# A change to a kernel

A Trainium2 kernel in raw Bass. Each change is traced through the code before it is run; then its result is given, and at the end why.

## The inputs

From the reference program:

~~~python
kernel_name = 'mk_gnn_preln_d1_gnn_r8_f757e2'
_drawn_inputs = setup_inputs
def setup_inputs(seed: int=0):
    np.random.seed(seed)
    _w = jnp.asarray
    def _rec_inputs():
        import jax
        import jax.numpy as jnp
        _gk = jax.random.key(seed)
        x = -0.0005121 + 1.001 * jax.random.normal(jax.random.fold_in(_gk, 1), (6250, 64), jnp.float32)
        src = jax.random.randint(jax.random.fold_in(_gk, 2), (200000,), 0, 6250, jnp.int32)
        dst = jax.random.randint(jax.random.fold_in(_gk, 3), (200000,), 0, 6250, jnp.int32)
        _o = jnp.argsort(dst, stable=True)
        src = src[_o]
        dst = dst[_o]
        node_vec = jax.random.uniform(jax.random.fold_in(_gk, 12), (6250,), jnp.float32, 0.0, 0.999957)
        return (x, src, dst, node_vec)
    x, src, dst, node_vec = _rec_inputs()
    def _L0_gnn_setup():
        import jax, jax.numpy as jnp
        import numpy as np
        N_NODES = 6250
        N_EDGES = 50000
        D_IN = 64
        D_OUT = 64
        G_HID = 128
        F_HID = 64
        HEADS = 4
        NEG_SLOPE = 0.2
        def _lrelu(v):
            return jnp.where(v >= 0, v, NEG_SLOPE * v)
        key = jax.random.key(seed)
        ks = jax.random.split(key, 8)
        x = jax.random.normal(ks[0], (N_NODES, D_IN), dtype=jnp.float32)
        edge_index = jax.random.randint(ks[1], (2, N_EDGES), 0, N_NODES, dtype=jnp.int64)
        pos = jax.random.uniform(ks[2], (N_NODES,), dtype=jnp.float32)
        s = 0.05
        gate_w1 = jax.random.normal(ks[3], (HEADS, F_HID, 2 * D_IN), dtype=jnp.float32) * s
        gate_w2 = jax.random.normal(ks[4], (HEADS, 1, F_HID), dtype=jnp.float32) * s
        msg_w1 = jax.random.normal(ks[5], (HEADS, G_HID, 2 * D_IN), dtype=jnp.float32) * s
        msg_w2 = jax.random.normal(ks[6], (HEADS, D_OUT, G_HID), dtype=jnp.float32) * s
        return {'x': x, 'edge_index': edge_index, 'pos': pos, 'gate_w1': gate_w1, 'gate_w2': gate_w2, 'msg_w1': msg_w1, 'msg_w2': msg_w2}
    _L0_gnn_all = _L0_gnn_setup()
    _L0_gnn_in = {k: v for k, v in _L0_gnn_all.items() if k in ('gate_w1', 'gate_w2', 'msg_w1', 'msg_w2')}
    del _L0_gnn_all
    return {'x': x, 'src': src, 'dst': dst, 'node_vec': node_vec, 'L0_gnn_gate_w1': _L0_gnn_in['gate_w1'], 'L0_gnn_gate_w2': _L0_gnn_in['gate_w2'], 'L0_gnn_msg_w1': _L0_gnn_in['msg_w1'], 'L0_gnn_msg_w2': _L0_gnn_in['msg_w2']}
def setup_inputs(seed=0):
    import zlib
    import numpy as np
    out = dict(_drawn_inputs(seed))
    spreads = {}
    factors = {}
    for name, (base, spread) in spreads.items():
        noise = np.random.default_rng([zlib.crc32(name.encode()), seed]).standard_normal(out[name].shape)
        drawn = base * np.exp(spread * noise) if base else spread * noise
        out[name] = jnp.asarray(drawn.astype(out[name].dtype))
    for name, factor in factors.items():
        out[name] = (out[name] * factor).astype(out[name].dtype)
    return out
~~~

## The kernel

This version passes the check below. Parts that the changes do not touch are left out, as marked.

~~~python
from contextlib import ExitStack
import concourse.bass as bass
from concourse import mybir
F32 = mybir.dt.float32
F16 = mybir.dt.float16
F32R = mybir.dt.float32r
BF16 = mybir.dt.bfloat16
I32 = mybir.dt.int32
ALU = mybir.AluOpType
ACT = mybir.ActivationFunctionType
AX = mybir.AxisListType
RMAX = bass.bass_isa.ReduceOp.max
P = 128
NEG_SLOPE = 0.2
EPS = 1e-5
GROUP = 256
TILES = GROUP // P
# ... lines 18 to 24 stand in the diff
    E = src.shape[0]
    HEADS, G_HID, _ = msg_w1.shape
    F_HID = gate_w1.shape[1]
    assert D == 64 and G_HID == P and F_HID == 64 and HEADS == 4
    BLOCKS = -(-N // P)
    LAST = N - (BLOCKS - 1) * P
# ... lines 31 to 39 stand in the diff
    GROUPS += -GROUPS % SLOTS
# ... lines 41 to 49 stand in the diff
    VALS = HEADS * D
# ... lines 51 to 59 stand in the diff
    place_d = nc.dram_tensor("place_d", [TC * P, P], BF16).ap()
    place_flat = place_d.rearrange("t p -> (t p)")
    node_d = nc.dram_tensor("node_d", [BUCKETS * P, HROW], F32).ap()
    with ExitStack() as ctx:
        def sb(name, shape, dt):
            return ctx.enter_context(nc.sbuf_tensor(name, shape, dt))
        def ps(name, shape, dt=F32):
            return ctx.enter_context(nc.psum_tensor(name, shape, dt))
        def sem(name):
            return ctx.enter_context(nc.semaphore(name))
        ident = sb("ident", [P, P], F32)
        ident_h = sb("ident_h", [P, P], F16)
# ... lines 72 to 77 stand in the diff
        iota_group = sb("iota_group", [P, GROUPS], F32)
        xs = sb("xs", [P, BLOCKS, D], F32)
# ... lines 80 to 84 left out
        w1 = sb("w1", [P, HID_CHUNKS, P], F32)
# ... lines 86 to 102 left out
        work = acc[:, :, :].rearrange("p b r -> p (b r)")[:, 0:8 * NJ].rearrange("p (k j) -> p k j", j=NJ)
        h32 = work[:, 6:8, :].rearrange("p k j -> p (k j)")[:, 0:BLOCKS * D].rearrange("p (b d) -> p b d", d=D)
        mask = sb("mask", [P, NJ], BF16)
        src_i, blk_i, rank_p, rank_t = (work[:, k, :].bitcast(I32) for k in range(4))
        cum, rank, picked = work[:, 4, :], work[:, 5, :], work[:, 6:8, :]
# ... lines 108 to 137 stand in the diff
        stage_addr = sb("stage_addr", [P, 2, BATCH], I32)
        skey = sb("skey", [P, T], I32)
        sdst = sb("sdst", [P, T], I32)
        splace = sb("splace", [P, T], F32)
        splace_b = sb("splace_b", [P, TC * P], BF16)
        place_t = sb("place_t", [P, TC, P], BF16)
# ... lines 144 to 160 left out
        empty = skey[:, 3 * BLOCKS * HEADS:(3 * HEADS + 1) * BLOCKS].bitcast(F32)
# ... lines 162 to 168 stand in the diff
        ps_w = [ps_a[c][:, 0, :].rearrange("p (a e) -> p a e", a=2) for c in range(PAIRS)]
        s_const = sem("s_const")
# ... lines 171 to 187 left out
        s_sign = sem("s_sign")
# ... lines 189 to 199 left out
        s_staged = sem("s_staged")
        s_seen = sem("s_seen")
        s_scat = [sem(f"s_scat{u}") for u in range(2)]
        s_latep = sem("s_latep")
        s_lstaged = sem("s_lstaged")
        s_late = [sem(f"s_late{u}") for u in range(2)]
        s_moved = sem("s_moved")
        s_summed = sem("s_summed")
        s_tally = sem("s_tally")
        s_skey = sem("s_skey")
        s_place = sem("s_place")
        s_pt = sem("s_pt")
        s_ptc = sem("s_ptc")
        s_pout = sem("s_pout")
# ... lines 214 to 234 left out
        s_clear = sem("s_clear")
# ... lines 236 to 242 stand in the diff
        def _(sp):
            sp.wait_ge(s_pre, 2)
            sp.dma_start(src_i[0:FULL, :], src[0:FULL * NJ].rearrange("(p j) -> p j", j=NJ)).then_inc(s_ein, 16)
            sp.dma_start(src_i[FULL:FULL + 1, 0:REST], src[FULL * NJ:E].rearrange("(p j) -> p j", p=1)).then_inc(s_ein, 16)
            sp.dma_start(dst_i[0:FULL, :], dst[0:FULL * NJ].rearrange("(p j) -> p j", j=NJ)).then_inc(s_ein, 16)
# ... lines 248 to 257 left out
            sp.dma_start(w1[:, 2:2 + HEADS, :], msg_w1.rearrange("h f e -> f h e")).then_inc(s_win, 16)
            for h in range(HEADS):
                sp.dma_start(w2[(h % 2) * D:(h % 2 + 1) * D, h // 2, :], msg_w2[h, :, :]).then_inc(s_win, 16)
            sp.dma_start(key_d, skey[:, :]).then_inc(s_pad, 16)
            sp.wait_ge(s_node, 1)
# ... lines 263 to 273 stand in the diff
                blk = sp.value_load(blk_row[0:1, bass.ds(g, 1)], min_val=0, max_val=BLOCKS)
                if not (isinstance(g, int) and g < SLOTS):
                    sp.wait_ge(s_x, g - SLOTS + 1)
                    sp.wait_ge(s_pick, g - SLOTS + 1)
                sp.dma_start(hblk[:, u, :], node_d[bass.ds(blk * P, P), 0:D]).then_inc(s_in[u], 16)
                sp.dma_start(place_bc[:, u, :],
                             place_flat[bass.ds(g * GROUP, GROUP)].rearrange("(o n) -> o n", o=1)
# ... lines 281 to 302 stand in the diff
            sp.dma_start(out[(BLOCKS - 1) * P:N, :], xc[0:LAST, BLOCKS - 1, :]).then_inc(s_out, 16)
            sp.wait_ge(s_out, 32)
        @block.gpsimd
        def _(pool):
            pool.memset(ident[:, :], 0.0).then_inc(s_const, 1)
# ... lines 308 to 312 left out
            pool.iota(iota_group[:, :], pattern=[[1, GROUPS]], base=0, channel_multiplier=0,
                      allow_small_or_imprecise_dtypes=True).then_inc(s_const, 1)
            pool.wait_ge(s_const, 5)
            pool.affine_select(out=ident[:, :], in_=ident[:, :], compare_op=ALU.not_equal, fill=1.0,
                               base=0, pattern=[[-1, P]], channel_multiplier=1).then_inc(s_const, 1)
# ... lines 318 to 335 stand in the diff
            def add_picked(b, u):
# ... lines 337 to 354 left out
            with pool.Fori(0, NJ_EARLY // (2 * BATCH)) as j:
                for u in range(2):
# ... lines 357 to 365 stand in the diff
            pool.wait_ge(s_place, 1)
            pool.wait_ge(s_nout, 16)
            def gather(g, i, u):
# ... lines 369 to 376 left out
                for t in range(TILES):
                    pool.indirect_dma_start(
                        out=rows[:, u, t, :], out_offset=None, in_=node_d,
                        in_offset=bass.IndirectOffsetOnAxis(ap=idx[:, u, t:t + 1], axis=0)).then_inc(s_rows[u], 16)
            def weigh(g, s):
                pool.wait_ge(s_wgt, g + 1)
                pool.tensor_tensor(vals[:, s, :, 0:VALS].rearrange("p t (h d) -> p t h d", d=D),
# ... lines 384 to 390 stand in the diff
                        if not first:
# ... lines 392 to 412 stand in the diff
            for h in range(HEADS):
# ... lines 414 to 428 stand in the diff
            signs(0, True)
# ... lines 430 to 460 left out
            def step(g, u, late, left=3, done=2):
                s = u % 2
                if done > 1:
                    high(g - 2, s)
                if left > 2:
                    copy_feat(g + 2, (u + 2) % 3)
                if left > 1:
                    relu(g + 1, 1 - s, 0)
                if done > 0:
                    exponentials(g - 1, 1 - s)
                if left > 1:
                    relu(g + 1, 1 - s, 1)
                    relu(g + 1, 1 - s, 2)
                if late and done > 0:
                    leaving(g - 1, 1 - s)
                act.wait_ge(s_l2, g + 1)
                if not (isinstance(g, int) and g < 1):
                    act.wait_ge(s_beta, g)
                act.activation(scaled[:, :, :], ps_b[:, :, 0:VALS + HEADS], ACT.Copy,
                               scale=NEG_SLOPE).then_inc(s_scaled, 1)
            def run(begin, end, late):
                g = begin * SLOTS
                copy_feat(g, 0)
                copy_feat(g + 1, 1)
                for c in range(PAIRS):
                    relu(g, 0, c)
                for u in range(SLOTS):
                    step(g + u, u, late, done=u)
                with act.Fori(begin + 1, end - 1) as i:
                    for u in range(SLOTS):
                        step(i * SLOTS + u, u, late)
                for u in range(SLOTS):
                    step((end - 1) * SLOTS + u, u, late, left=SLOTS - u)
                if late:
                    leaving(end * SLOTS - 1, 1)
                high(end * SLOTS - 2, 0)
# ... lines 497 to 504 stand in the diff
            def link(ins):
                chain[0] += 1
                ins.then_inc(s_v, 1)
                dve.wait_ge(s_v, chain[0])
# ... lines 509 to 579 left out
            dve.tensor_tensor(w2_lo[:, :], w2t[:, :], w2_hi[:, :], ALU.subtract).then_inc(s_wcopy, 1)
# ... lines 581 to 625 stand in the diff
            dve.tensor_copy(blk_row[:, GROUPS // 2:GROUPS], ps_a_flat[1][:, 0:GROUPS // 2]).then_inc(s_blkrow, 1)
# ... lines 627 to 631 left out
            def early_places(b, u):
# ... lines 633 to 640 left out
                dve.tensor_tensor_scan(cums[u], ones_b[:, 0:NJ_EARLY], masks[u], cur[:, 0:1],
                                       ALU.mult, ALU.add).then_inc(s_cum, 1)
                dve.tensor_scalar(bucket[:, :], bucket[:, :], 1.0, None, ALU.add).then_inc(s_first, 1)
# ... lines 644 to 652 stand in the diff
            with dve.Fori(2, BUCKETS // 2) as b2:
                for u in range(2):
# ... lines 655 to 672 stand in the diff
                link(dve.tensor_scalar(rank_t[:, a:b], rank_i[:, a:b], 7, None, ALU.logical_shift_right))
                link(dve.scalar_tensor_tensor(rank_i[:, a:b], rank_p[:, a:b], float(T), rank_t[:, a:b],
                                              ALU.mult, ALU.add))
# ... lines 676 to 705 stand in the diff
                    dve.wait_ge(s_x, g - 1)
# ... lines 707 to 734 left out
            def low(g, s):
# ... lines 736 to 738 left out
                dve.tensor_tensor(vals_lo[:, s, :, :], vals[:, s, :, :], vals_hi[:, s, :, :].bitcast(F32),
                                  ALU.subtract).then_inc(s_vals, 1)
            def leaving(g, s):
                if not (isinstance(g, int) and g < 2):
                    dve.wait_ge(s_seg, g - 1)
# ... lines 744 to 753 stand in the diff
                    dve.wait_ge(s_weighed, g - 1)
# ... lines 755 to 767 stand in the diff
                    compare(g + 3, i + (u + 3) // SLOTS, (u + 3) % SLOTS)
                if done > 2:
                    add_up(g - 3, blk)
                if done > 1:
                    low(g - 2, s)
                if done > 0 and not late:
                    leaving(g - 1, 1 - s)
                if left > 1:
                    relu_low(g + 1, 1 - s, 0)
                if done > 0:
                    weights(g - 1, 1 - s, (u - 1) % SLOTS)
                    if late:
                        weigh(g - 1, 1 - s)
# ... lines 781 to 802 stand in the diff
                add_up(g - 2, blks[0])
                low(g - 1, 0)
                if not late:
                    leaving(g, 1)
                weights(g, 1, SLOTS - 1)
                if late:
                    weigh(g, 1)
# ... lines 810 to 819 stand in the diff
            sums = acc[:, 0:BLOCKS, VALS:VALS + HEADS]
# ... lines 821 to 837 left out
        def _(pe):
# ... lines 839 to 846 left out
            for k in range(2):
                last = pe.transpose(ps_x[:, 0, k * P:(k + 1) * P], w2[:, k, :], ident[:, :])
# ... lines 849 to 853 left out
            for k in range(2):
                last = pe.matmul(ps_b[:, 0, VALS:VALS + HEADS], w1[:, k, :],
# ... lines 856 to 875 stand in the diff
                pe.wait_ge(s_rows[u], (i + 1) * 32)
                if not (isinstance(g, int) and g < 1):
                    pe.wait_ge(s_feat, g)
                for part in range(2):
                    cols = slice(part * D, (part + 1) * D)
                    pe.matmul(ps_x[0:D, part, :], hblk[:, u, :].bitcast(F16)[:, cols], pick[:, u % 2, :], start=True, stop=True)
                    for t in range(TILES):
                        last = pe.matmul(ps_x[D:P, part, t * P:(t + 1) * P], rows[:, u, t, 0:D].bitcast(F16)[:, cols], ident_h[:, :],
# ... lines 884 to 935 left out
            def step(i, u, left=3, done=2):
                g = i * SLOTS + u
                if left > 2:
                    features(g + 2, i + (u + 2) // SLOTS, (u + 2) % SLOTS)
                if left > 1:
                    layer1(g + 1, (u + 1) % 3)
# ... lines 942 to 948 stand in the diff
                layer1(g, 0)
                for u in range(SLOTS):
                    step(begin, u, done=u)
# ... lines 952 to 969 stand in the diff
# ... lines 970 to 986 left out
~~~

## The check

Each version is built for the chip and then run in the instruction-level simulator with its race detector on. The run must end, and the outputs must be finite and agree with the reference within bounds. A version can fail by a data race, a semaphore race, a deadlock, NaN or inf, wrong values, a read of memory that it has not written, or a refusal by the build. The simulator fills memory that was never written with NaN and refuses most reads of bytes that still belong to an earlier tile.

## Change 1, to the kernel above

~~~diff
--- before.py
+++ after.py
@@ -18,7 +18,7 @@
 SLOTS = 6
 BATCH = 8
 LATE_BATCH = SLOTS
-LATE = 720
+NJ_EARLY = 608
 PAD_KEY = 255
 def gnn_preln_kernel(nc, x, src, dst, node_vec, gate_w1, gate_w2, msg_w1, msg_w2, out):
     N, D = x.shape
@@ -31,9 +31,7 @@
     BUCKETS = BLOCKS + 1
     NJ = -(-E // P)
     NJ += -NJ % (2 * BATCH)
-    LATE_BODIES = LATE // (2 * LATE_BATCH)
-    NJ_LATE = LATE_BODIES * 2 * LATE_BATCH
-    NJ_EARLY = NJ - NJ_LATE
+    NJ_LATE = NJ - NJ_EARLY
     FULL = E // NJ
     REST = E - FULL * NJ
     GROUPS = (P * NJ + BUCKETS * (GROUP - 1)) // GROUP
@@ -41,9 +39,12 @@
     BODIES = GROUPS // SLOTS
     T = GROUPS * TILES
     TC = -(-T // P)
-    EARLY_BODIES = LATE_BODIES + 1
-    T_EARLY = EARLY_BODIES * SLOTS * TILES
-    TC_EARLY = -(-T_EARLY // P)
+    RUN_1 = (P * NJ_EARLY - BUCKETS * (GROUP - 1)) // GROUP // SLOTS
+    COLS_1 = NJ_EARLY + (RUN_1 - 1) * 2 * LATE_BATCH
+    RUN_2 = RUN_1 + (NJ - COLS_1) // (2 * LATE_BATCH) + 1
+    COLS = (0, NJ_EARLY, COLS_1, NJ)
+    RUNS = (0, RUN_1, RUN_2, BODIES)
+    TILE = tuple(r * SLOTS * TILES for r in RUNS)
     SHARED = BUCKETS // 2
     HID_CHUNKS = (HEADS * F_HID + HEADS * G_HID) // P
     PAIRS = HID_CHUNKS // 2
@@ -51,9 +52,10 @@
     VROW = VALS + HEADS + 1
     VCOLS = VROW + VROW % 2
     HROW = D + 1
-    assert EARLY_BODIES * SLOTS <= (P * NJ_EARLY - BUCKETS * (GROUP - 1)) // GROUP
-    assert NJ_EARLY % (2 * BATCH) == 0 and NJ_EARLY // (2 * BATCH) > BUCKETS + 1
-    assert TC_EARLY <= 8 and TC - TC_EARLY + 1 <= 16 and 2 * BUCKETS <= P
+    assert (NJ - COLS_1) % (2 * LATE_BATCH) == 0
+    assert RUN_2 * SLOTS <= (P * COLS_1 - BUCKETS * (GROUP - 1)) // GROUP
+    assert NJ_EARLY % (2 * BATCH) == 0 and NJ_EARLY // (2 * BATCH) > BUCKETS // 2 + 1
+    assert 2 * BUCKETS <= P and all(-(-TILE[r + 1] // P) - TILE[r] // P <= 8 for r in range(3))
     assert FULL == P - 1 and BUCKETS <= F_HID and D * 2 == P
     key_d = nc.dram_tensor("key_d", [P, T], I32).ap()
     key_flat = key_d.rearrange("p (t o) -> (p t) o", o=1)
@@ -72,6 +74,7 @@
         ident_b = sb("ident_b", [P, P], BF16)
         before = sb("before", [P, P], F32)
         steps = sb("steps", [P, P], F32)
+        steps_3 = sb("steps_3", [P, P], F32)
         ones = sb("ones", [P, P], F32)
         iota_row = sb("iota_row", [P, P], F32)
         iota_col = sb("iota_col", [P, 1], F32)
@@ -108,30 +111,35 @@
         masks = [mask[:, 0:NJ_EARLY], work[:, 0, :].bitcast(BF16)[:, 0:NJ_EARLY]]
         cums = [work[:, k, 0:NJ_EARLY] for k in (4, 2)]
         moves = [work[:, k, 0:NJ_EARLY] for k in (1, 3)]
+        moves_2 = [work[:, k, NJ_EARLY:2 * NJ_EARLY] for k in (1, 3)]
+        moved_late = work[:, 1, 0:COLS_1 - NJ_EARLY]
         count_mask = work[:, 3, :].bitcast(BF16)[:, 0:NJ_LATE]
+        past_3 = work[:, 0, 0:GROUPS]
         dst_i = sb("dst_i", [P, NJ], I32)
         blk_b = sb("blk_b", [P, NJ], BF16)
         ones_b = sb("ones_b", [P, NJ], BF16)
         bias = sb("bias", [P, 1], F32)
-        sign_sum = sb("sign_sum", [P, 2, BUCKETS + 1], F32)
-        count = sb("count", [P, 2, BUCKETS], F32)
-        totals = sb("totals", [P, 4, BUCKETS], F32)
+        sign_sum = sb("sign_sum", [P, 3, BUCKETS + 1], F32)
+        count = sb("count", [P, 3, BUCKETS], F32)
         grp_i = sb("grp_i", [P, BUCKETS], I32)
-        full = sb("full", [P, BUCKETS], F32)
-        left = sb("left", [P, BUCKETS], F32)
-        left_at = sb("left_at", [P, BUCKETS], F32)
+        full = sb("full", [P, 2, BUCKETS], F32)
+        groups = sb("groups", [P, BUCKETS], F32)
+        at = sb("at", [P, 3, BUCKETS], F32)
         ends = sb("ends", [P, P], F32)
-        end_full, end_left = ends[:, 0:BUCKETS], ends[:, BUCKETS:2 * BUCKETS]
-        early_tab = sb("early_tab", [P, BUCKETS, 3], F32)
-        late_tab = sb("late_tab", [P, BUCKETS], F32)
+        ends_3 = sb("ends_3", [P, BUCKETS], F32)
+        w1_flat = w1[:, :, :].rearrange("p c e -> p (c e)")
+        totals = w1_flat[:, 0:6 * BUCKETS].rearrange("p (k b) -> p k b", b=BUCKETS)
+        early_tab = w1_flat[:, 6 * BUCKETS:11 * BUCKETS].rearrange("p (b k) -> p b k", k=5)
+        late_tab = w1_flat[:, 11 * BUCKETS:15 * BUCKETS].rearrange("p (b k) -> p b k", k=4)
         end_col = sb("end_col", [P, 1], F32)
+        end_col_3 = sb("end_col_3", [P, 1], F32)
         tmp_b = sb("tmp_b", [P, BUCKETS], F32)
         blk_row = sb("blk_row", [P, GROUPS], I32)
         bucket = sb("bucket", [P, 1], F32)
         bucket_l = sb("bucket_l", [P, 1], F32)
         bucket_c = sb("bucket_c", [P, 1], F32)
-        cur = sb("cur", [P, 3], F32)
-        cur_l = sb("cur_l", [P, 1], F32)
+        cur = sb("cur", [P, 5], F32)
+        cur_l = sb("cur_l", [P, 4], F32)
         sign_out = mask[:, :]
         rank_i = sb("rank_i", [P, NJ], I32)
         stage_key = sb("stage_key", [P, 2, BATCH], I32)
@@ -162,7 +170,8 @@
         ps_a = [ps(f"ps_a{c}", [P, 2, GROUP]) for c in range(PAIRS)]
         ps_x = ps("ps_x", [P, 2, GROUP])
         ps_b = ps("ps_b", [P, TILES, 512])
-        ps_s = ps("ps_s", [P, 512])[:, 0:VCOLS]
+        ps_s_bank = ps("ps_s", [P, 512])
+        ps_s = ps_s_bank[:, 0:VCOLS]
         ps_t = ps("ps_t", [P, 8, P], BF16)
         ps_pos = ps_b[:, 0, 0:64]
         ps_a_flat = [ps_a[c][:, :, :].rearrange("p a g -> p (a g)") for c in range(PAIRS)]
@@ -236,7 +245,7 @@
         s_final = sem("s_final")
         s_out = sem("s_out")
         block = ctx.enter_context(nc.Block())
-        N_CONST = 12
+        N_CONST = 14
         N_XIN = 4
         N_WIN = 6
         @block.sync
@@ -263,11 +272,13 @@
             sp.dma_start(node_d.rearrange("(b p) r -> p b r", p=P), node[:, :, :]).then_inc(s_nout, 16)
             for u in range(2):
                 sp.wait_ge(s_scat[u], 16 * NJ_EARLY // 2)
-            sp.dma_start(skey[:, 0:T_EARLY], key_d[:, 0:T_EARLY]).then_inc(s_skey, 16)
+            sp.dma_start(skey[:, 0:TILE[1]], key_d[:, 0:TILE[1]]).then_inc(s_skey, 16)
             sp.wait_ge(s_ptc, 1)
-            sp.dma_start(place_d[0:TC_EARLY * P, :].rearrange("(a t) p -> t a p", t=P),
-                         place_t[:, 0:TC_EARLY, :]).then_inc(s_pout, 16)
-            sp.wait_ge(s_pout, 16)
+            blocks = -(-TILE[1] // P)
+            sp.dma_start(place_d[0:blocks * P, :].rearrange("(a t) p -> t a p", t=P),
+                         place_t[:, 0:blocks, :]).then_inc(s_pout, 16)
+            places_out = 16
+            sp.wait_ge(s_pout, places_out)
             sp.wait_ge(s_nout, 16)
             sp.wait_ge(s_blkrow, 1)
             def load(g, i, u):
@@ -281,22 +292,24 @@
                              .to_broadcast([P, GROUP])).then_inc(s_in[u], 16)
             for u in range(SLOTS):
                 load(u, 0, u)
-            with sp.Fori(1, EARLY_BODIES) as i:
-                for u in range(SLOTS):
-                    load(i * SLOTS + u, i, u)
-            for u in range(2):
-                sp.wait_ge(s_late[u], 16 * NJ_LATE // 2)
-            sp.dma_start(skey[:, T_EARLY:T], key_d[:, T_EARLY:T]).then_inc(s_skey, 16)
-            sp.wait_ge(s_ptc, 3)
-            if T_EARLY % P:
-                sp.dma_start(place_d[T_EARLY:TC_EARLY * P, :],
-                             place_t[T_EARLY % P:P, TC_EARLY - 1, :]).then_inc(s_pout, 16)
-            sp.dma_start(place_d[TC_EARLY * P:TC * P, :].rearrange("(a t) p -> t a p", t=P),
-                         place_t[:, TC_EARLY:TC, :]).then_inc(s_pout, 16)
-            sp.wait_ge(s_pout, 48 if T_EARLY % P else 32)
-            with sp.Fori(EARLY_BODIES, BODIES) as i:
-                for u in range(SLOTS):
-                    load(i * SLOTS + u, i, u)
+            for r in range(3):
+                with sp.Fori(max(RUNS[r], 1), RUNS[r + 1]) as i:
+                    for u in range(SLOTS):
+                        load(i * SLOTS + u, i, u)
+                if r < 2:
+                    for u in range(2):
+                        sp.wait_ge(s_late[u], (RUNS[r + 1] - 1 - r) * 16 * LATE_BATCH)
+                    a, z = TILE[r + 1:r + 3]
+                    sp.dma_start(skey[:, a:z], key_d[:, a:z]).then_inc(s_skey, 16)
+                    sp.wait_ge(s_ptc, r + 2)
+                    if a % P:
+                        sp.dma_start(place_d[a:a + P - a % P, :], place_t[a % P:P, a // P, :]).then_inc(s_pout, 16)
+                        places_out += 16
+                    k, end = -(-a // P), -(-z // P)
+                    sp.dma_start(place_d[k * P:end * P, :].rearrange("(a t) p -> t a p", t=P),
+                                 place_t[:, k:end, :]).then_inc(s_pout, 16)
+                    places_out += 16
+                    sp.wait_ge(s_pout, places_out)
             sp.wait_ge(s_final, 1)
             sp.dma_start(out[0:(BLOCKS - 1) * P, :].rearrange("(b p) d -> p b d", p=P),
                          xc[:, 0:BLOCKS - 1, :]).then_inc(s_out, 16)
@@ -318,18 +331,23 @@
             pool.affine_select(out=before[:, :], in_=ones[:, :], compare_op=ALU.is_gt, fill=0.0,
                                base=0, pattern=[[1, P]], channel_multiplier=-1).then_inc(s_const, 1)
             pool.affine_select(out=steps[:, :], in_=ones[:, :], compare_op=ALU.is_gt, fill=0.0,
-                               base=2 * BUCKETS - 1, pattern=[[0, P]], channel_multiplier=-1).then_inc(s_const, 1)
-            pool.wait_ge(s_const, 8)
+                               base=2 * BUCKETS, pattern=[[0, P]], channel_multiplier=-1).then_inc(s_const, 1)
+            pool.affine_select(out=steps_3[:, :], in_=ones[:, :], compare_op=ALU.is_gt, fill=0.0,
+                               base=BLOCKS, pattern=[[0, P]], channel_multiplier=-1).then_inc(s_const, 1)
+            pool.wait_ge(s_const, 9)
             pool.tensor_copy(ident_h[:, :], ident[:, :]).then_inc(s_const, 1)
             pool.tensor_copy(ident_b[:, :], ident[:, :]).then_inc(s_const, 1)
             pool.memset(rank[:, :], 0.0).then_inc(s_const, 1)
             pool.affine_select(out=steps[:, :], in_=steps[:, :], compare_op=ALU.not_equal, fill=-float(BLOCKS),
                                base=-BLOCKS, pattern=[[0, P]], channel_multiplier=1).then_inc(s_const, 1)
+            pool.wait_ge(s_const, N_CONST - 1)
+            pool.affine_select(out=steps[:, :], in_=steps[:, :], compare_op=ALU.not_equal, fill=-float(BLOCKS),
+                               base=-(BUCKETS + BLOCKS), pattern=[[0, P]], channel_multiplier=1).then_inc(s_const, 1)
             pool.wait_ge(s_wmax, 1)
             pool.partition_all_reduce(w_all[:, :], w_abs[:, :], P, RMAX).then_inc(s_wmaxa, 1)
             pool.wait_ge(s_const, N_CONST)
             def add_places(b, u):
-                pool.wait_ge(s_moved, b + 1)
+                pool.wait_ge(s_moved, 3 * b + 3)
                 pool.tensor_tensor(moves[u], moves[u], cums[u], ALU.add).then_inc(s_summed, 1)
                 if not (isinstance(b, int) and b < 2):
                     add_picked(b - 2, u)
@@ -357,9 +375,9 @@
                     pool.wait_ge(s_staged, j * 4 + (2 * u + 2))
                     pool.sem_inc(s_seen, 1)
                     scatter(u, 0, BATCH, s_scat)
-            def late_scatter(i, u):
+            def late_scatter(n, u):
                 if u % (SLOTS // 2) == 0:
-                    pool.wait_ge(s_lstaged, i * 4 + (2 if u == 0 else 4))
+                    pool.wait_ge(s_lstaged, n * 4 + (2 if u == 0 else 4))
                     pool.sem_inc(s_seen, 1)
                 k = 2 * (u % (SLOTS // 2))
                 scatter(u // (SLOTS // 2), k, k + 2, s_late)
@@ -384,7 +402,7 @@
                                    beta[:, s, :, 0:VALS].rearrange("p t (h d) -> p t h d", d=D),
                                    vals[:, s, :, VALS:VALS + HEADS].unsqueeze(3).to_broadcast([P, TILES, HEADS, D]),
                                    ALU.mult).then_inc(s_weighed, 1)
-            def body(i, late, first=False, last=False):
+            def body(r, i, first=False, last=False):
                 for u in range(SLOTS):
                     g = i * SLOTS + u
                     if u == 0:
@@ -392,21 +410,20 @@
                             gather(g + SLOTS - 1, i, SLOTS - 1)
                     elif not last:
                         gather(g + SLOTS - 1, i + 1, u - 1)
-                    if late:
+                    if r < 2:
                         if not last:
-                            late_scatter(i, u)
+                            late_scatter(i - r, u)
                     else:
                         weigh(g, u % 2)
-            def run(begin, end, late):
+            for r in range(3):
+                begin, end = RUNS[r:r + 2]
+                pool.wait_ge(s_place, 2 * r + 1)
                 for u in range(SLOTS):
                     gather(begin * SLOTS + u, begin, u)
-                body(begin, late, first=True)
+                body(r, begin, first=True)
                 with pool.Fori(begin + 1, end - 1) as i:
-                    body(i, late)
-                body(end - 1, late, last=True)
-            run(0, EARLY_BODIES, True)
-            pool.wait_ge(s_place, 3)
-            run(EARLY_BODIES, BODIES, False)
+                    body(r, i)
+                body(r, end - 1, last=True)
         @block.scalar
         def _(act):
             act.wait_ge(s_pre, 5)
@@ -414,15 +431,15 @@
                 act.dma_start(w2t[(h % 2) * F_HID:(h % 2 + 1) * F_HID,
                                   VALS + h // 2 * HEADS + h:VALS + h // 2 * HEADS + h + 1],
                               gate_w2[h, :, :].rearrange("o f -> f o")).then_inc(s_win, 16)
-            parts = ((0, NJ_EARLY), (NJ_EARLY, NJ))
+            parts = tuple(zip(COLS[:-1], COLS[1:]))
             act.wait_ge(s_blk, 1)
             def signs(b, both):
-                for k, (a, z) in enumerate(parts[0:1 + both]):
+                for k, (a, z) in enumerate(parts if both else parts[0:1]):
                     act.activation(sign_out[:, a:z], blk_b[:, a:z], ACT.Sign, bias=bias[:, 0:1],
                                    accum_out=sign_sum[:, k, bass.ds(b, 1)]).then_inc(s_sign, 1)
             def count_buckets(begin, end, both):
                 with act.Fori(begin, end) as b:
-                    act.wait_ge(s_sign, b * 2 if both else b + (SHARED + 1))
+                    act.wait_ge(s_sign, b * 3 if both else b + 2 * (SHARED + 1))
                     act.activation(bias[:, :], bias[:, :], ACT.Copy, bias=-1.0).then_inc(s_bias, 1)
                     act.wait_ge(s_bias, b)
                     signs(b, both)
@@ -497,8 +514,8 @@
                 exponentials(end * SLOTS - 1, 1)
                 high(end * SLOTS - 1, 1)
             act.wait_ge(s_place, 2)
-            run(0, EARLY_BODIES, True)
-            run(EARLY_BODIES, BODIES, False)
+            for r in range(3):
+                run(RUNS[r], RUNS[r + 1], late=(r < 2))
         @block.vector
         def _(dve):
             chain = [0]
@@ -581,45 +598,60 @@
             with dve.Fori(0, BUCKETS - SHARED) as b:
                 dve.tensor_scalar(count_mask, blk_b[:, NJ_EARLY:NJ], bucket_c[:, 0:1], None,
                                   ALU.is_equal).then_inc(s_tally, 1)
-                dve.wait_ge(s_tally, b * 3 + 1)
-                dve.tensor_reduce(count[:, 1, bass.ds(b + SHARED, 1)], count_mask, AX.X, ALU.add).then_inc(s_tally, 1)
+                dve.wait_ge(s_tally, b * 4 + 1)
+                for k in (1, 2):
+                    dve.tensor_reduce(count[:, k, bass.ds(b + SHARED, 1)],
+                                      count_mask[:, COLS[k] - NJ_EARLY:COLS[k + 1] - NJ_EARLY],
+                                      AX.X, ALU.add).then_inc(s_tally, 1)
                 dve.tensor_scalar(bucket_c[:, :], bucket_c[:, :], 1.0, None, ALU.add).then_inc(s_tally, 1)
-                dve.wait_ge(s_tally, b * 3 + 3)
-            dve.wait_ge(s_sign, BUCKETS + SHARED + 1)
+                dve.wait_ge(s_tally, b * 4 + 4)
+            dve.wait_ge(s_sign, BUCKETS + 2 * (SHARED + 1))
             link(dve.memset(sign_sum[:, 0, BUCKETS:BUCKETS + 1], -float(NJ_EARLY)))
-            for k, end in enumerate((BUCKETS, SHARED)):
+            for k, end in enumerate((BUCKETS, SHARED, SHARED)):
                 link(dve.tensor_tensor(count[:, k, 0:end], sign_sum[:, k, 0:end], sign_sum[:, k, 1:end + 1],
                                        ALU.subtract))
                 last = dve.tensor_scalar(count[:, k, 0:end], count[:, k, 0:end], 0.5, None, ALU.mult)
             last.then_inc(s_count, 1)
             dve.wait_ge(s_pref, 1)
-            link(dve.tensor_copy(totals[:, :, :].rearrange("p k b -> p (k b)"), ps_s[:, 0:4 * BUCKETS]))
-            pre_early, pre_late, all_early, all_late = (totals[:, k, :] for k in range(4))
-            link(dve.tensor_copy(grp_i[:, :], all_early))
-            link(dve.tensor_scalar(grp_i[:, :], grp_i[:, :], GROUP.bit_length() - 1, None, ALU.logical_shift_right))
-            link(dve.tensor_copy(full[:, :], grp_i[:, :]))
-            link(dve.tensor_tensor_scan(end_full, ones[:, 0:BUCKETS], full[:, :], 0.0, ALU.mult, ALU.add))
-            link(dve.scalar_tensor_tensor(tmp_b[:, :], full[:, :], -float(GROUP), all_early, ALU.mult, ALU.add))
-            link(dve.tensor_tensor(tmp_b[:, :], tmp_b[:, :], all_late, ALU.add))
-            link(dve.tensor_scalar(grp_i[:, :], tmp_b[:, :], float(GROUP - 1), None, ALU.add))
-            link(dve.tensor_scalar(grp_i[:, :], grp_i[:, :], GROUP.bit_length() - 1, None, ALU.logical_shift_right))
-            link(dve.tensor_copy(left[:, :], grp_i[:, :]))
-            link(dve.tensor_tensor_scan(end_left, ones[:, 0:BUCKETS], left[:, :], ends[:, BUCKETS - 1:BUCKETS],
-                                        ALU.mult, ALU.add))
-            link(dve.tensor_tensor(left_at[:, :], end_left, left[:, :], ALU.subtract))
-            link(dve.tensor_tensor(tmp_b[:, :], end_full, full[:, :], ALU.subtract))
-            link(dve.scalar_tensor_tensor(tmp_b[:, :], tmp_b[:, :], float(GROUP), pre_early, ALU.mult, ALU.add))
-            dve.tensor_scalar(early_tab[:, :, 0:1].rearrange("p b o -> p (b o)"), tmp_b[:, :], -1.0, None, ALU.add)
-            dve.tensor_scalar(early_tab[:, :, 1:2].rearrange("p b o -> p (b o)"), end_full, float(GROUP), None, ALU.mult)
-            link(dve.tensor_tensor(late_tab[:, :], left_at[:, :], end_full, ALU.subtract))
-            link(dve.tensor_scalar(early_tab[:, :, 2:3].rearrange("p b o -> p (b o)"), late_tab[:, :], float(GROUP), None,
-                                   ALU.mult))
-            link(dve.tensor_tensor(late_tab[:, :], left_at[:, :], full[:, :], ALU.subtract))
-            link(dve.scalar_tensor_tensor(late_tab[:, :], late_tab[:, :], float(GROUP), all_early, ALU.mult, ALU.add))
-            link(dve.tensor_tensor(late_tab[:, :], late_tab[:, :], pre_late, ALU.add))
-            link(dve.tensor_scalar(late_tab[:, :], late_tab[:, :], -1.0, None, ALU.add))
+            link(dve.tensor_copy(w1_flat[:, 0:6 * BUCKETS], ps_s_bank[:, 0:6 * BUCKETS]))
+            before_0, before_1, before_2, all_0, all_1, all_2 = (totals[:, k, :] for k in range(6))
+            link(dve.tensor_tensor(all_1, all_1, all_0, ALU.add))
+            link(dve.tensor_tensor(all_2, all_2, all_1, ALU.add))
+            first_group = 0.0
+            for k, (edges, scan) in enumerate(((all_0, ends[:, 0:BUCKETS]), (all_1, ends[:, BUCKETS:2 * BUCKETS]),
+                                               (all_2, ends_3[:, :]))):
+                link(dve.tensor_scalar(grp_i[:, :], edges, float(GROUP - 1 if k == 2 else 0), None, ALU.add))
+                link(dve.tensor_scalar(grp_i[:, :], grp_i[:, :], GROUP.bit_length() - 1, None, ALU.logical_shift_right))
+                link(dve.tensor_copy(groups[:, :], grp_i[:, :]))
+                if k < 2:
+                    link(dve.tensor_copy(full[:, k, :], groups[:, :]))
+                if k > 0:
+                    link(dve.tensor_tensor(groups[:, :], groups[:, :], full[:, k - 1, :], ALU.subtract))
+                link(dve.tensor_tensor_scan(scan, ones[:, 0:BUCKETS], groups[:, :], first_group, ALU.mult, ALU.add))
+                first_group = scan[:, BUCKETS - 1:BUCKETS]
+                link(dve.tensor_tensor(at[:, k, :], scan, groups[:, :], ALU.subtract))
+                if k > 0:
+                    link(dve.tensor_tensor(at[:, k, :], at[:, k, :], full[:, k - 1, :], ALU.subtract))
+                link(dve.tensor_scalar(at[:, k, :], at[:, k, :], float(GROUP), None, ALU.mult))
+            for k in range(2):
+                link(dve.tensor_scalar(full[:, k, :], full[:, k, :], float(GROUP), None, ALU.mult))
+            def column(tab, k):
+                return tab[:, :, k:k + 1].rearrange("p b o -> p (b o)")
+            link(dve.scalar_tensor_tensor(column(early_tab, 0), at[:, 0, :], -1.0, before_0, ALU.add, ALU.add))
+            for k in range(2):
+                link(dve.tensor_tensor(column(early_tab, 1 + 2 * k), at[:, 0, :], full[:, k, :], ALU.add))
+                link(dve.tensor_tensor(column(early_tab, 2 + 2 * k), at[:, k + 1, :], at[:, k, :], ALU.subtract))
+            link(dve.scalar_tensor_tensor(column(late_tab, 0), at[:, 1, :], -1.0, before_1, ALU.add, ALU.add))
+            link(dve.tensor_tensor(column(late_tab, 0), column(late_tab, 0), all_0, ALU.add))
+            link(dve.tensor_tensor(column(late_tab, 1), at[:, 1, :], full[:, 1, :], ALU.add))
+            link(dve.tensor_tensor(column(late_tab, 2), at[:, 2, :], at[:, 1, :], ALU.subtract))
+            link(dve.scalar_tensor_tensor(column(late_tab, 3), at[:, 2, :], -1.0, before_2, ALU.add, ALU.add))
+            link(dve.tensor_tensor(column(late_tab, 3), column(late_tab, 3), all_1, ALU.add))
             link(dve.tensor_tensor(ends[:, :], ends[:, :], ident[:, :], ALU.mult))
-            link(dve.tensor_reduce(end_col[:, :], ends[:, :], AX.X, ALU.add))
+            dve.tensor_reduce(end_col[:, :], ends[:, :], AX.X, ALU.add)
+            link(dve.tensor_tensor(ends_3[:, :], ends_3[:, :], ident[:, 0:BUCKETS], ALU.mult))
+            link(dve.tensor_reduce(end_col_3[:, :], ends_3[:, :], AX.X, ALU.add))
+            link(dve.tensor_scalar(past_3, iota_group[:, :], end_col_3[:, 0:1], None, ALU.is_ge))
             dve.tensor_scalar(iota_group[:, :], iota_group[:, :], end_col[:, 0:1], None, ALU.is_ge).then_inc(s_past, 1)
             dve.wait_ge(s_blkp, 1)
             dve.tensor_copy(blk_row[:, 0:GROUPS // 2], ps_a_flat[0][:, 0:GROUPS // 2])
@@ -644,9 +676,13 @@
                 dve.wait_ge(s_cum, b + 1)
                 dve.tensor_scalar(moves[u], cums[u], cur[:, 1:2], cur[:, 2:3],
                                   ALU.is_ge, ALU.mult).then_inc(s_moved, 1)
+                dve.tensor_scalar(moves_2[u], cums[u], cur[:, 3:4], cur[:, 4:5],
+                                  ALU.is_ge, ALU.mult).then_inc(s_moved, 1)
                 if not (isinstance(b, int) and b < 1):
                     pick_places(b - 1, 1 - u)
-                dve.wait_ge(s_moved, b + 1)
+                dve.wait_ge(s_moved, 3 * b + 2)
+                dve.tensor_tensor(moves[u], moves[u], moves_2[u], ALU.add).then_inc(s_moved, 1)
+                dve.wait_ge(s_moved, 3 * b + 3)
                 dve.wait_ge(s_first, 2 * b + 2)
             for b in range(4):
                 early_places(b, b % 2)
@@ -655,18 +691,25 @@
                     early_places(b2 * 2 + u, u)
             pick_places(BUCKETS - 1, 1)
             def late_places(b):
-                cols = slice(NJ_EARLY, NJ)
-                dve.tensor_copy(cur_l[:, :], late_tab[:, bass.ds(b, 1)]).then_inc(s_latep, 1)
+                cols, part_1, part_2 = (slice(*COLS[1::2]), slice(*COLS[1:3]), slice(*COLS[2:4]))
+                dve.tensor_copy(cur_l[:, :], late_tab[:, bass.ds(b, 1), :].rearrange("p b k -> p (b k)")).then_inc(s_latep, 1)
                 dve.tensor_scalar(mask[:, cols], blk_b[:, cols], bucket_l[:, 0:1], None, ALU.is_equal).then_inc(s_latep, 1)
-                dve.wait_ge(s_latep, b * 6 + 2)
-                dve.tensor_tensor_scan(cum[:, cols], ones_b[:, cols], mask[:, cols], cur_l[:, 0:1],
+                dve.wait_ge(s_latep, b * 9 + 2)
+                dve.tensor_tensor_scan(cum[:, part_1], ones_b[:, part_1], mask[:, part_1], cur_l[:, 0:1],
                                        ALU.mult, ALU.add).then_inc(s_latep, 1)
-                dve.wait_ge(s_latep, b * 6 + 3)
+                dve.tensor_tensor_scan(cum[:, part_2], ones_b[:, part_2], mask[:, part_2], cur_l[:, 3:4],
+                                       ALU.mult, ALU.add).then_inc(s_latep, 1)
+                dve.wait_ge(s_latep, b * 9 + 4)
+                dve.tensor_scalar(moved_late, cum[:, part_1], cur_l[:, 1:2], cur_l[:, 2:3],
+                                  ALU.is_ge, ALU.mult).then_inc(s_latep, 1)
+                dve.wait_ge(s_latep, b * 9 + 5)
+                dve.tensor_tensor(cum[:, part_1], cum[:, part_1], moved_late, ALU.add).then_inc(s_latep, 1)
+                dve.wait_ge(s_latep, b * 9 + 6)
                 dve.tensor_tensor(picked[:, 0, cols], cum[:, cols], mask[:, cols], ALU.mult).then_inc(s_latep, 1)
-                dve.wait_ge(s_latep, b * 6 + 4)
+                dve.wait_ge(s_latep, b * 9 + 7)
                 dve.tensor_tensor(rank[:, cols], rank[:, cols], picked[:, 0, cols], ALU.add).then_inc(s_latep, 1)
                 dve.tensor_scalar(bucket_l[:, :], bucket_l[:, :], 1.0, None, ALU.add).then_inc(s_latep, 1)
-                dve.wait_ge(s_latep, b * 6 + 6)
+                dve.wait_ge(s_latep, b * 9 + 9)
             def addresses(a, b):
                 link(dve.tensor_copy(rank_i[:, a:b], rank[:, a:b]))
                 dve.tensor_scalar(rank_p[:, a:b], rank_i[:, a:b], P - 1, None, ALU.bitwise_and)
@@ -676,30 +719,32 @@
             def stage(j, u, batch, staged):
                 dve.tensor_copy(stage_addr[:, u, 0:batch], rank_i[:, bass.ds(j, batch)]).then_inc(staged, 1)
                 dve.tensor_copy(stage_key[:, u, 0:batch], dst_i[:, bass.ds(j, batch)]).then_inc(staged, 1)
-            def stage_early(j):
-                for u in range(2):
-                    dve.wait_ge(s_scat[u], j * (16 * BATCH))
-                    stage(j * (2 * BATCH) + u * BATCH, u, BATCH, s_staged)
+            def stage_early(j, u):
+                dve.wait_ge(s_scat[u], j * (16 * BATCH))
+                stage(j * (2 * BATCH) + u * BATCH, u, BATCH, s_staged)
             dve.wait_ge(s_rank, BUCKETS)
             addresses(0, NJ_EARLY)
             for u in range(2):
                 stage(u * BATCH, u, BATCH, s_staged)
-            with dve.Fori(1, BUCKETS + 1) as j:
-                stage_early(j)
-                late_places(j - 1)
-            with dve.Fori(BUCKETS + 1, NJ_EARLY // (2 * BATCH)) as j:
-                stage_early(j)
+            with dve.Fori(1, BUCKETS // 2 + 1) as j:
+                for u in range(2):
+                    stage_early(j, u)
+                    late_places(j * 2 + (u - 2))
+            with dve.Fori(BUCKETS // 2 + 1, NJ_EARLY // (2 * BATCH)) as j:
+                for u in range(2):
+                    stage_early(j, u)
             addresses(NJ_EARLY, NJ)
             dve.memset(acc[:, :, :], 0.0).then_inc(s_clear, 1)
-            def decode(a, b, loads):
-                dve.wait_ge(s_skey, 16 * loads)
+            def decode(r):
+                a, b = TILE[r:r + 2]
+                dve.wait_ge(s_skey, 16 * (r + 1))
                 dve.tensor_scalar(sdst[:, a:b], skey[:, a:b], 8, None, ALU.logical_shift_right).then_inc(s_place, 1)
                 link(dve.tensor_scalar(skey[:, a:b], skey[:, a:b], 255, None, ALU.bitwise_and))
                 dve.tensor_copy(splace[:, a:b], skey[:, a:b])
                 dve.tensor_copy(splace_b[:, a:b], skey[:, a:b]).then_inc(s_place, 1)
-            def turned(k, a, b):
-                dve.wait_ge(s_pt, k)
-                dve.tensor_copy(place_t[:, a:b, :], ps_t[:, 0:b - a, :]).then_inc(s_ptc, 1)
+                dve.wait_ge(s_pt, r + 1)
+                k, end = a // P, -(-b // P)
+                dve.tensor_copy(place_t[:, k:end, :], ps_t[:, 0:end - k, :]).then_inc(s_ptc, 1)
             def compare(g, i, u):
                 dve.wait_ge(s_in[u], (i + 1) * 32)
                 if not (isinstance(g, int) and g < 2):
@@ -744,10 +789,10 @@
                 dve.tensor_tensor(leave[:, s, :, :], iota_row[:, :].unsqueeze(1).to_broadcast([P, TILES, P]),
                                   splace[:, bass.ds(g * TILES, TILES)].unsqueeze(2).to_broadcast([P, TILES, P]),
                                   ALU.is_equal).then_inc(s_leave, 1)
-            def stage_late(i, slot):
-                if not isinstance(i, int):
-                    dve.wait_ge(s_late[slot], i * (16 * LATE_BATCH))
-                stage(i * (2 * LATE_BATCH) + (NJ_EARLY + slot * LATE_BATCH), slot, LATE_BATCH, s_lstaged)
+            def stage_late(n, slot):
+                if not (isinstance(n, int) and n < 1):
+                    dve.wait_ge(s_late[slot], n * (16 * LATE_BATCH))
+                stage(n * (2 * LATE_BATCH) + (NJ_EARLY + slot * LATE_BATCH), slot, LATE_BATCH, s_lstaged)
             def leaky(g, s):
                 dve.wait_ge(s_scaled, g + 1)
                 if not (isinstance(g, int) and g < 2):
@@ -755,13 +800,14 @@
                     dve.wait_ge(s_expa, g - 1)
                 dve.tensor_tensor(beta[:, s, :, :], ps_b[:, :, 0:VALS + HEADS], scaled[:, :, :],
                                   ALU.max).then_inc(s_beta, 1)
-            def step(i, u, late, done=3, left=4):
+            def step(r, i, u, done=3, left=4):
                 g = i * SLOTS + u
                 s = u % 2
                 if done > 0:
                     leaky(g - 1, 1 - s)
+                late = r < 2
                 if late and left > SLOTS and u in (0, 2):
-                    stage_late(i, u // 2)
+                    stage_late(i - r, u // 2)
                 if done > 2:
                     blk = dve.value_load(blk_row[0:1, bass.ds(g - 3, 1)], min_val=0, max_val=BLOCKS)
                 if left > 3:
@@ -781,22 +827,22 @@
                 if left > 1:
                     relu_low(g + 1, 1 - s, 1)
                     relu_low(g + 1, 1 - s, 2)
-            def run(begin, end, late):
+            def run(r):
+                begin, end = RUNS[r:r + 2]
+                late = r < 2
                 for u in range(3):
                     compare(begin * SLOTS + u, begin, u)
                 for c in range(PAIRS):
                     relu_low(begin * SLOTS, 0, c)
                 for u in range(SLOTS):
-                    step(begin, u, late, done=u, left=SLOTS + 1)
+                    step(r, begin, u, done=u, left=SLOTS + 1)
                 with dve.Fori(begin + 1, end - 1) as i:
                     for u in range(SLOTS):
-                        step(i, u, late, left=SLOTS + 1)
+                        step(r, i, u, left=SLOTS + 1)
                 if late:
-                    decode(T_EARLY, T, 2)
-                    turned(2, TC_EARLY - 1, TC_EARLY + 7)
-                    turned(3, TC_EARLY + 7, TC)
+                    decode(r + 1)
                 for u in range(SLOTS):
-                    step(end - 1, u, late, left=SLOTS - u)
+                    step(r, end - 1, u, left=SLOTS - u)
                 g = end * SLOTS - 1
                 blks = [dve.value_load(blk_row[0:1, k:k + 1], min_val=0, max_val=BLOCKS) for k in (g - 2, g - 1, g)]
                 leaky(g, 1)
@@ -810,10 +856,9 @@
                 low(g, 1)
                 add_up(g - 1, blks[1])
                 add_up(g, blks[2])
-            decode(0, T_EARLY, 1)
-            turned(1, 0, TC_EARLY)
-            run(0, EARLY_BODIES, True)
-            run(EARLY_BODIES, BODIES, False)
+            decode(0)
+            for r in range(3):
+                run(r)
             mean = stat[:, 0, 0:1]
             dve.tensor_scalar(mean, power[:, 5:6].bitcast(F32), 1.0 / HEADS, None, ALU.mult)
             dve.wait_ge(s_acc, GROUPS)
@@ -856,20 +901,22 @@
                                  w2t[:, VALS + k * HEADS:VALS + (k + 1) * HEADS], start=(k == 0), stop=(k == 1))
             last.then_inc(s_lin, 1)
             pe.wait_ge(s_count, 1)
-            pe.matmul(ps_s[:, 0:2 * BUCKETS], before[:, :], count[:, :, :].rearrange("p k b -> p (k b)"), start=True, stop=True)
-            pe.matmul(ps_s[:, 2 * BUCKETS:4 * BUCKETS], ones[:, :], count[:, :, :].rearrange("p k b -> p (k b)"),
+            pe.matmul(ps_s_bank[:, 0:3 * BUCKETS], before[:, :], count[:, :, :].rearrange("p k b -> p (k b)"), start=True, stop=True)
+            pe.matmul(ps_s_bank[:, 3 * BUCKETS:6 * BUCKETS], ones[:, :], count[:, :, :].rearrange("p k b -> p (k b)"),
                       start=True, stop=True).then_inc(s_pref, 1)
             pe.wait_ge(s_past, 1)
             pe.wait_ge(s_wcopy, 1)
             for k in range(2):
-                last = pe.matmul(ps_a_flat[k][:, 0:GROUPS // 2], steps[:, :],
-                                 iota_group[:, k * (GROUPS // 2):(k + 1) * (GROUPS // 2)], start=True, stop=True)
+                half = slice(k * (GROUPS // 2), (k + 1) * (GROUPS // 2))
+                pe.matmul(ps_a_flat[k][:, 0:GROUPS // 2], steps[:, :], iota_group[:, half], start=True, stop=False)
+                last = pe.matmul(ps_a_flat[k][:, 0:GROUPS // 2], steps_3[:, :], past_3[:, half],
+                                 start=False, stop=True)
             last.then_inc(s_blkp, 1)
-            def turn(k, a, b):
-                if k > 1:
-                    pe.wait_ge(s_ptc, k - 1)
-                for c in range(a, b):
-                    last = pe.transpose(ps_t[:, c - a, :], splace_b[:, c * P:(c + 1) * P], ident_b[:, :])
+            def turn(r):
+                pe.wait_ge(s_place, 2 * r + 2)
+                k, end = TILE[r] // P, -(-TILE[r + 1] // P)
+                for c in range(k, end):
+                    last = pe.transpose(ps_t[:, c - k, :], splace_b[:, c * P:(c + 1) * P], ident_b[:, :])
                 last.then_inc(s_pt, 1)
             def features(g, i, u):
                 pe.wait_ge(s_pick, g + 1)
@@ -942,7 +989,8 @@
                 layer2(g, u % 2, u % 3)
                 if done > 1:
                     segment(g - 2, u % 2)
-            def run(begin, end):
+            def run(r):
+                begin, end = RUNS[r:r + 2]
                 g = begin * SLOTS
                 features(g, begin, 0)
                 features(g + 1, begin, 1)
@@ -952,18 +1000,15 @@
                 with pe.Fori(begin + 1, end - 1) as i:
                     for u in range(SLOTS):
                         step(i, u)
-                if begin == 0:
-                    pe.wait_ge(s_place, 4)
-                    turn(2, TC_EARLY - 1, TC_EARLY + 7)
-                    turn(3, TC_EARLY + 7, TC)
+                if r < 2:
+                    turn(r + 1)
                 for u in range(SLOTS):
                     step(end - 1, u, left=SLOTS - u)
                 segment(end * SLOTS - 2, 0)
                 segment(end * SLOTS - 1, 1)
-            pe.wait_ge(s_place, 2)
-            turn(1, 0, TC_EARLY)
-            run(0, EARLY_BODIES)
-            run(EARLY_BODIES, BODIES)
+            turn(0)
+            for r in range(3):
+                run(r)
 _INS = ['x', 'src', 'dst', 'node_vec', 'L0_gnn_gate_w1', 'L0_gnn_gate_w2', 'L0_gnn_msg_w1', 'L0_gnn_msg_w2']
 _OUTS = [((6250, 64), 'float32')]
 def kernel(**inputs):
~~~

### Trace

1. Hunks in order.
- `NJ_EARLY = 608`; derived run tables `RUNS`, `COLS`, `TILE`; new asserts.
- New `steps_3`, `moves_2`, `moved_late`, `past_3`, `at`, `groups`, `ends_3`; `sign_sum` and `count` get three parts; `totals`, `early_tab`, `late_tab` move into `w1_flat`.
- `ps_s_bank` names the whole bank. `N_CONST` 14.
- SP: three runs, with `s_late`, `s_skey`, `s_ptc`, `s_pout` per run.
- Pool: extra selects, `s_moved` stride 3, `late_scatter(i - r, u)`, `s_place` wait per run.
- ACT: three sign parts, three runs.
- DVE: counting, tables, early and late places, `decode(r)`, `run(r)`.
- PE: 150-column count matmuls, accumulated `steps`/`steps_3`, `turn(r)`.

2. Constants. E=200000 and N=6250 give BLOCKS=49, BUCKETS=50, NJ=1568, FULL=127, REST=864. GROUPS=833 padded to 834, BODIES=139, T=1668, TC=14. RUN_1=254//6=42, COLS_1=608+41·12=1100, RUN_2=42+39+1=82. So TILE=(0,504,984,1668). Asserts: 468%12=0; 492<=500; 608%16=0; 38>26; chunks 4, 5, 7, all <=8. All hold.

3. `s_const`. Five by `pool.wait_ge(s_const, 5)`, then ident 6, before 7, steps 8, steps_3 9; wait 9; four more make 13; wait 13; last select 14. Can the two in-place selects on `steps` overlap across Pool cores? The wait for 13 covers the first one, as the Trainium skill's GPSIMD page requires between Pool instructions. It matches `N_CONST`.

4. Counting. `signs(0, True)` gives 3. For b=25 the wait is 75 and the total becomes 78; b=26 waits 26+52=78; the end is 102=`BUCKETS + 2 * (SHARED + 1)`. DVE `s_tally` counts mask, two reduces, bucket: 4 per trip, waits 4b+1 and 4b+4. Slices [0:492] and [492:960] cover `count_mask`, which fills 480 words of work[3]. Columns 0..24 and 25..49 of parts 1 and 2 are both written.

5. PSUM. 6·50=300 columns fit the 512 of `ps_s_bank`. The second `start=True` clears bits only; the first group is already complete, so its data stays. The `steps_3` matmul uses `start=False` straight after its `start=True` mate in the same bank, 417 columns. Accumulation is right.

6. Does moving the tables into `w1` destroy weights? 15·50=750 of 768 words. PE reads `w1[:, k, :]` before `s_lin`; DVE's first write follows `dve.wait_ge(s_pref, 1)`, a later PE matmul. The skill's TensorE page says matmuls complete in program order, so that read is over. Other `w1` readers are in left-out lines. The printed layout has transposes going to `ps_w`, and nothing printed reads `w1` afterwards.

7. Table arithmetic. Part 0: `full[0]`=floor(all_0/256), at_0=256·start. Part 1 takes floor of the cumulative count minus full_0, at_1=256·(start_1−full_0); part 2 uses ceiling and full_1. An early edge has position at_0+r; crossing at_0+256·full_0 adds at_1−at_0, crossing at_0+256·full_1 adds at_2−at_1. Columns 1..4 of `early_tab` hold exactly those, after `full` is scaled. `late_tab` adds all_0 to before_1 and cumulative all_1 to before_2. Correct.

8. Block per group. `steps` is 1 for p<100 with −49 at rows 49 and 99; `steps_3` is 1 for p<49. Each full pass returns to 0 and the third stops at 49, within `max_val=BLOCKS`. `end_col` is reduced without a link, but two linked later DVE instructions precede its use, and DVE is strict FIFO. `past_3` reads `iota_group` before the linked overwrite.

9. Aliases in `work`. `past_3` is work[0]; `masks[1]` reuses it only after `dve.wait_ge(s_blkp, 1)`, past the PE read. `moves_2` lies at 608..1215 of rows 1 and 3, clear of `moves`. `moved_late` is row 1 0..491, after `s_rank` shows the early places done.

10. Early places. Increments per b: 3b+1, 3b+2, then the sum 3b+3 behind a wait for 3b+2. Pool waits `3 * b + 3`. `moves_2[u]` has only DVE readers, finished by 3b+3. The copy into `cur` is in left-out lines; `early_tab` and `cur` now have 5 columns.

11. Late places. Nine increments; waits 2, 4, 5, 6, 7, 9 stand before every dependent read. b=`j * 2 + (u - 2)` runs 0..49 for j=1..25. `stage_early` goes j=1..37, two slots each.

12. Late scatter. Run 0 handles n=0..40 (492 columns); SP waits 41·96. Run 1, i=42..80, gives n=41..79; SP waits 80·96, and 608+960=1568. `s_lstaged` is 4n+2 and 4n+4 on both sides. Could run 1 scatters overlap SP's second `key_d` read? Pool waits `s_place` 3, which `decode(1)` raises only after `s_skey` 32.

13. Turns. `turn(1)` reuses `ps_t` without an `s_ptc` wait; `s_place` 4 follows DVE's copy of turn 0 on the FIFO, so it is ordered. `turn(0)` reads columns 504..511, unwritten by `decode(0)`; the passing version read 732..767 likewise and 1668..1791 are never decoded, so an initial fill must exist in left-out lines. `place_d` rows 504..511 and 984..1023 are rewritten after the `s_pout` waits (16, 48, 80), and earlier loads read other rows.

14. ACT now runs `leaving` in run 1 on `splace[504:984]` while waiting only `s_place` 2 at the top. Is that a race? DVE's `decode(1)` precedes `compare(252)`; PE `features(252)` waits `s_pick`, and ACT consumes PE's results for group 252 before `leaving(252)`. Ordered transitively.

15. Deadlock. Before `decode(1)` DVE has compared group 248, so `s_pick` is 249; SP's load of 251 needs 246. PE has issued features 247 before `turn(1)`. SP then reaches the key DMA, and Pool's scatters ended in body 40. Run 1 repeats this shape around group 491. No cycle.

16. SBUF grows by about 140 bytes; the total cannot be formed. Scalars, scans and dtypes keep the forms already used.

17. No fault was found. The riskiest accesses are the tables in `w1`, closed by `dve.wait_ge(s_pref, 1)`, and ACT's `leaving`, closed through `s_pick`. The forecast is a pass, with left-out `w1` uses as the remaining doubt.

Verdict before the run: it passes the check (chance of passing: 83 in 100).

### Result

The version passed the check.

## Why change 1 passed

A near version failed with a data race:

~~~text
RaceCondition: Single-core race (core 0)
READ(steps) without proper synchronization with prior op WRITE(steps) which is Pool instruction #18, but this READ is only synchronized with Pool instructions through #17.
Prior Instruction I-790 :  PL TensorScalarAffineSelect out=[dt.float32@steps_set:[[128, 128], [1, 128]]] in=[R[Pool_val_-1035730944_791], dt.float32@steps_set:[[128, 128], [1, 128]]] base=-49 pattern=[[0, 128]] channel_multiplier=1 compare_op=AluOpType.not_equal fill_value=nan  update:S[s_const]++1
[cut]
~~~

From that version to this one:

~~~diff
--- before.py
+++ after.py
@@ -246,5 +246,5 @@
         s_out = sem("s_out")
         block = ctx.enter_context(nc.Block())
-        N_CONST = 13
+        N_CONST = 14
         N_XIN = 4
         N_WIN = 6
~~~

`steps` is built by three Pool selects. The last two rewrite it in place: the first puts `-float(BLOCKS)` at row 49, the second at row 99 (`base=-(BUCKETS + BLOCKS)`). The second reads what the first writes, so it needs that write finished.

Counting `s_const`: 5 at `pool.wait_ge(s_const, 5)`, then `ident` 6, `before` 7, `steps` 8, `steps_3` 9, `ident_h` 10, `ident_b` 11, `rank` 12, first rewrite 13, second 14. With `N_CONST = 14`, `pool.wait_ge(s_const, N_CONST - 1)` asks for 13, which includes the first rewrite. `pool.wait_ge(s_const, N_CONST)` asks for 14, which includes the second.

The near version differs only in `N_CONST = 13`, so the wait asks for 12 and stops at the `rank` memset. The message names the uncovered write, I-790, with `base=-49`: the first rewrite, Pool #18, while the read is ordered only through #17. The reader is cut from the message. It is likely the second rewrite, since a wait for 13 would cover I-790.

The rule, a read must be synchronized with the prior write, comes from the message. On a chip both selects start at partition 0, so each Q7 core meets its own 16 partitions. Harm there is not run.

The trace in hindsight. The forecast was right. Step 3 decided it; its count to 14 recounts correctly.
Step 3, "as the Trainium skill's GPSIMD page requires between Pool instructions": that page asks for the wait when a different core wrote the partitions; both selects start at partition 0, so the message supplies the rule.
Step 6, "has transposes going to `ps_w`": only the alias is printed; the printed transposes write `ps_x` and `ps_t`.
Step 8, "two linked later DVE instructions": three stand between, the `ends_3` product, its reduce and `past_3`. The same step's "linked overwrite" is not linked: it raises `s_past`, and the link that orders it is the one on `past_3` before it.
The pass settles, for the simulator, the doubts over left-out `w1` readers, the unwritten columns 504 to 511 and `leaving` on ACT. Steps 6, 10, 13 and 14 leaned on left-out lines.

To carry over. When a setup sequence gains semaphore increments and its waits are written from a constant such as `N_CONST`, recount every increment in order and check that the wait before an in-place rewrite includes the previous write of the same buffer.
